# Mamba-style selective-scan mixer with token-shift feed-forward layers

A Trainium2 kernel in raw Bass, and a series of changes to it. Each change is traced through the code, then its result is given.

The mixer walks each batch row in chunks of 256 tokens, and each chunk in 32 visits, one per block of 128 channels and group of four states; a visit has two halves of two states, numbered p = 0 to 63. For each half ACT writes the decay exponentials into one of three one-bank PSUM buffers `ps_da` and raises `s_da`. DVE scans them, in place for even p and for the visits in `ALL_IN_PSUM`, otherwise into the SBUF buffer `hp`, and raises `s_sc`; DVE (`times_c`, `s_m2`) or Pool multiplies the states by C, and PE turns the products onto `ps_y`. Before ACT refills a bank it waits for `s_sc`, or in `keep_psum` for `s_m2` or `s_m2x`, and saves the last state. In the visits that `before_visit` names, 6 and 22, the first half's exponentials are issued at the end of the visit before.

## The inputs

The reference program's inputs, by name, type and shape:

~~~text
L0_attn_inp: float32 [4, 2048, 512]
L0_attn_W_in: float32 [512, 2048]
L0_attn_conv_w: float32 [4, 1, 1024]
L0_attn_conv_b: float32 [1024]
L0_attn_W_x: float32 [1024, 32]
L0_attn_W_dt: float32 [1024, 1024]
L0_attn_b_dt: float32 [1024]
L0_attn_W_out: float32 [1024, 512]
L0_attn_A: float32 [1024, 16]
L0_attn_D: float32 [1024]
L0_ffn_W_r: float32 [512, 512]
L0_ffn_W_k: float32 [512, 512]
L0_ffn_W_v: float32 [512, 512]
L0_ffn_mu_r: float32 [512]
L0_ffn_mu_k: float32 [512]
~~~

## The kernel

This version passes the check below. Parts that the changes do not touch are left out, as marked.

~~~python
from contextlib import ExitStack
import concourse.bass as bass
from concourse import mybir
F32 = mybir.dt.float32
F32R = mybir.dt.float32r
ALU = mybir.AluOpType
ACT = mybir.ActivationFunctionType
P = 128
BATCH, SEQ, DM = 4, 2048, 512
DI, DS, KC = 1024, 16, 4
EPS = 1e-5
NB = DM // P
ND = DI // P
PAD_L, PAD_R = 1, 2
FT = 512
FJ = FT // P
FC = SEQ // FT
NX = FC
T = 256
TJ = T // P
TH = T + PAD_L + PAD_R
MC = SEQ // T
SG = 4
SD = 2
NG = DS // SG
NU = NG * ND
NC = 4
NX2 = 2
NH = 8
NM = 4
NL = 4
NA = 3
NP = 2
ROW = SEQ + PAD_L + PAD_R
def ffn_phase(nc, name, x_in, w_r, w_k, w_v, mu_r, mu_k, out, ahead, hT_pad=None):
# ... lines 36 to 38 left out
    with ExitStack() as ctx:
        def sb(n, shape, dt=F32):
            return ctx.enter_context(nc.sbuf_tensor(f"{name}_{n}", shape, dt))
        def sem(n):
            return ctx.enter_context(nc.semaphore(f"{name}_{n}"))
# ... lines 44 to 76 left out
        ps_kr = [ctx.enter_context(nc.psum_tensor(f"{name}_ps_kr{n}", [P, 512], F32)) for n in range(2)]
        ps_v = [ctx.enter_context(nc.psum_tensor(f"{name}_ps_v{n}", [P, 512], F32)) for n in range(FJ)]
        ps_t = [ctx.enter_context(nc.psum_tensor(f"{name}_ps_t{n}", [P, 512], F32)) for n in range(2)]
# ... lines 80 to 126 left out
        W_ORDER = (1, 0, 2)
        def groups(nth, of=range(NB)):
            return [(NB * nth + o, W_ORDER[nth], o) for o in of]
        def over_chunks(eng, prologue, body):
            if prologue:
                prologue()
            for b in range(BATCH - 1):
                for c in range(FC):
                    body(b, c, FC * b + c, 0)
            for c in range(FC):
                body(BATCH - 1, c, FC * (BATCH - 1) + c, FC - c)
# ... lines 138 to 215 left out
            def prologue():
                power(0, 0)
                first_shift()
                power(0, 1)
                shift(1, 1)
                power(0, 2)
            def body(b, c, i, left):
                if left == 0 or left > 2:
                    shift(i + 2, c % 2)
                if mixer:
                    power(1, norms_before_2(i, left))
                if left == 0 or left > 3:
                    power(0, norms_before_2(i, left) + 1 if mixer else i + 3)
            over_chunks(pool, prologue, body)
        @block.scalar
        def _(act):
# ... lines 232 to 268 left out
            def copy_r(i, tiles):
                if not (isinstance(i, int) and i == 0):
                    act.wait_ge(s_x1, FJ * i)
                for j in tiles:
                    act.wait_ge(s_kr, 2 * NB * i + NB + j + 1)
                    nc.scalar.activation(rt[:, j, :], ps_kr[j % 2][:, :], ACT.Tanh, scale=0.5).then_inc(s_kre, 1)
            def second_norm(i, c):
                act.wait_ge(s_nb, i + 1)
                for j in range(FJ):
                    nc.scalar.activation(h2[:, j, :], x[c][:, j, :], ACT.Identity, bias=shift2[:, j:j + 1],
                                         scale=rstd[:, 1, j:j + 1]).then_inc(s_h2, 1)
            def add_second_norm(i, c):
                for j in range(FJ):
# ... lines 282 to 284 left out
            def copy_h2T(i, blocks):
                for f in blocks:
                    act.wait_ge(s_t2, NB * i + f + 1)
                    nc.scalar.activation(h2T[:, f, 0:FT], ps_t[f % 2][:, :], ACT.Copy).then_inc(s_t2c, 1)
            def prologue():
                act.wait_ge(s_id, 3)
                copy_weights(0)
                copy_xhT(0, 0, True)
                first_high_xk()
                copy_weights(1, range(2))
                copy_k(0, range(2))
                high_xr(0)
                copy_weights(1, range(2, NB))
                copy_k(0, range(2, NB))
                copy_weights(2)
                copy_xhT(1, 1, False)
                copy_r(0, range(2))
                high_xk(1)
                copy_r(0, range(2, FJ))
                high_xr(1)
            def body(b, c, i, left):
                if left == 0 or left > 2:
                    copy_xhT(i + 2, c % 2, c + 2 == FC)
                if left == 0 or left > 1:
                    copy_k(i + 1)
                if mixer:
                    second_norm(i, c)
                if left == 0 or left > 1:
                    copy_r(i + 1, range(2))
                if mixer:
                    if left != 1:
                        add_second_norm(i, c)
                    act.wait_ge(s_ht, 2 * BATCH * 16 + 16 * i)
                    copy_h2T(i, range(2))
                if left == 0 or left > 2:
                    high_xk(i + 2)
                if left == 0 or left > 1:
                    copy_r(i + 1, range(2, FJ))
                if mixer:
                    copy_h2T(i, range(2, NB))
                if left == 0 or left > 2:
                    high_xr(i + 2)
            over_chunks(act, prologue, body)
        @block.vector
        def _(dve):
            V = nc.vector
            def moments(src, j):
                V.bn_stats(out=stats[:, j, :], in_=src[:, j, :]).then_inc(s_st, 1)
            def statistics(which, k):
# ... lines 334 to 340 left out
                dve.wait_ge(s_rs, k + 1)
            def norm(which, src, dst, k, done, before):
                for j in range(FJ):
                    moments(src, j)
# ... lines 345 to 373 left out
            def split_k(i):
                for d in range(NB):
                    dve.wait_ge(s_relu, NB * i + d + 1)
                    V.tensor_tensor(ka_lo[:, d, :], ka[:, d, :], ka_hi[:, d, :].bitcast(F32),
                                    ALU.subtract).then_inc(s_ka, 1)
            def centre(half):
                for c in range(2 * half, 2 * half + 2):
                    dve.wait_ge(s_mean, c + 1)
# ... lines 382 to 451 left out
        def _(pe):
            M = nc.tensor
# ... lines 454 to 531 left out
            def prologue():
                pe.wait_ge(s_id, 3)
                turn_weights(0)
                turn1(0)
                turn_weights(1, range(2))
                k_products(0, range(2))
                turn_weights(1, range(2, NB))
                k_products(0, range(2, NB))
                turn_weights(2)
                turn1(1)
                r_products(0)
            def w_in_means(half):
                for c in range(2 * half, 2 * half + 2):
                    if half:
# ... lines 546 to 550 left out
            def body(b, c, i, left):
                if mixer and left == 1:
                    pe.wait_ge(s_wi, 16 * 2)
                    pe.wait_ge(s_mw, 1)
                    pe.wait_ge(s_kre, 2 * NB * BATCH * FC)
                    w_in_means(0)
                v_products(i, c)
                if mixer and left == 1:
                    w_in_means(1)
                if left == 0 or left > 2:
                    turn1(i + 2)
                if left == 0 or left > 1:
                    k_products(i + 1)
                    r_products(i + 1, range(2))
                if mixer:
                    turn2(i, range(2))
                if left == 0 or left > 1:
                    r_products(i + 1, range(2, FJ))
                if mixer:
                    turn2(i, range(2, NB))
            over_chunks(pe, prologue, body)
def bcast(ap, n):
    return ap.unsqueeze(1).to_broadcast([ap.shape[0], n, ap.shape[1]])
def mixer_phase(nc, hT_pad, xs_in, ahead, w_dt, w_out, w_k, mu_r, mu_k, bc_dram, out):
    xs_v = xs_in.rearrange("b (c j p) d -> (b c) p j d", c=MC, p=P)
    out_v = out.rearrange("b (c j p) d -> (b c) p j d", c=MC, p=P)
    LAST = BATCH * MC - 1
    with ExitStack() as ctx:
        def sb(n, shape):
            return ctx.enter_context(nc.sbuf_tensor(f"mx_{n}", shape, F32))
        def sem(n):
            return ctx.enter_context(nc.semaphore(f"mx_{n}"))
# ... lines 583 to 594 left out
        bs = sb("bs", [P, NG, SG, T])
        cs = sb("cs", [P, NG, SG, T])
        bc = sb("bc", [2 * DS, T])
        dbu = sb("dbu", [P, NM, SG, T])
        hc = sb("hc", [P, NC, SD, T])
        hx = sb("hx", [P, NX2, SD, T])
        hp = sb("hp", [P, NH, SG - SD, T])
        xo = sb("xo", [P, TJ, DM])
        yt = sb("yt", [P, 2, T])
        ps_y = [ctx.enter_context(nc.psum_tensor(f"mx_ps_y{n}", [P, 512], F32)) for n in range(2)]
        ps_c = ctx.enter_context(nc.psum_tensor("mx_ps_c", [P, 512], F32))
        ps_da = [ctx.enter_context(nc.psum_tensor(f"mx_ps_da{n}", [P, SD, T], F32)) for n in range(NA)]
        ps_m = [ctx.enter_context(nc.psum_tensor(f"mx_ps_m{n}", [P, 512], F32)) for n in range(NP)]
        s_id = sem("ident_made")
        s_wv = ahead.s_wv
        s_wdt = sem("w_dt_loaded")
        s_wo = sem("w_out_loaded")
        s_ht = [ahead.s_h0, sem("hT_loaded1")]
        s_pi = sem("input_in_psum")
# ... lines 614 to 637 left out
        s_m2x = sem("second_psum_states_times_c")
        s_rcx = sem("second_psum_states_summed")
        s_kdx = sem("second_psum_state_kept")
        s_pr = sem("sbuf_states_times_c")
        s_rc = sem("psum_states_summed")
        s_r = sem("sbuf_states_summed")
        s_zc = sem("z_copied")
        s_zs = sem("z_silu")
        s_yt = sem("y_token_major_copied")
        s_yd = sem("skip_in_psum")
        s_yb = sem("y_turned_back")
        s_g = sem("gated")
        s_x = sem("xs_loaded")
        s_bz = sem("bc_cleared")
        s_ri = sem("residual_in_psum")
        s_o = sem("out_ready")
        s_out = ahead.s_x2
        block = ctx.enter_context(nc.Block())
        IN_AT = [NG * b - NU - 9 for b in range(ND)]
        GATE_AT = [NG * b - 11 for b in range(ND)]
        BC_AT, CLEAR = [-10], -1
        DU_AT = [NG * b - 2 for b in range(ND)]
        SB = ND // 2
        DT_AT = [NG * b - 8 for b in range(ND)]
        U_SILU_AT = [SB * NG * k - NU + 5 for k in range(ND // SB)]
        Z_SILU_AT = [SB * NG * k + 5 for k in range(ND // SB)]
        YT_AT = [NG * b + NG + 5 for b in range(ND)]
        BACK_AT = [NG * b + NG + 5 for b in range(ND)]
        YG_AT = [NG * b + NG + 6 for b in range(ND)]
        OUT_AT = [NU - 6, NU - 2, NU + 2, NU + 10, NU + 13, NU + 14, NU + 15, NU + 18]
        OUT_PARTS = len(OUT_AT) // TJ
        LAST_OUT_AT = [24, 26]
        RES_AT = [NU - 7, NU + 12]
        EVAC_AT = [NU + 12, NU + 20]
        TAPS, ZCOPY, COPY = 1, 1, 2
        RELU, EXP, LOG, ADD = 2, 2, 3, 5
        KEEP_LAG, SUMC_LAG, SUM_LAG = 1, 3, 4
        TIMES = list(range(0, NU - NG, 2)) + list(range(NU - NG, NU))
        TIMES_AT = [n + 4 if n < NU - NG else n + 3 for n in TIMES]
        EARLIEST = IN_AT[0]
        DA_BANK = [p % NA for p in range(2 * NU - 1)] + [1]
        ALL_IN_PSUM = (10, 11, 26, 27)
        NE = len(ALL_IN_PSUM)
        def before_visit(n):
            return any(n % NU == (at + 1) % NU for at in Z_SILU_AT)
        def in_psum(p):
            return p % 2 == 0 or p % (2 * NU) // 2 in ALL_IN_PSUM
        def extra(n):
            return sum(m < n for m in ALL_IN_PSUM)
        def step_to(n):
            k = 1
            while n - k in ALL_IN_PSUM:
                k += 1
            return k
# ... lines 692 to 695 left out
        def is0(i):
            return isinstance(i, int) and i == 0
        def due(units, n, i, lag=0):
            shifts = [s for s in (2, 1, 0, -1) if not isinstance(i, int) or 0 <= i + s <= LAST]
            return [(b, s) for s in shifts for b, at in enumerate(units) if at + lag == n - NU * s]
        def due_before(units, n, lag=0):
            return [(b, c) for c in (1, 0) for b, at in enumerate(units) if at + lag + NU * c == n]
        def due_after(units, n, lag=0):
            return [b for b, at in enumerate(units) if at + lag == NU + n]
        def y_sum(b):
            return ps_y[b % 2][:, 0:T]
        def m_bank(b):
            return ps_m[b % 2]
        def in_bank(b):
            return ps_m[(b + 1) % 2]
        def over_chunks(eng, prologue, body, epilogue=None):
            if prologue:
                prologue()
            for c in range(MC):
                body(c, c % 2, c == 0)
            with eng.Fori(1, BATCH - 1) as b:
                for c in range(MC):
                    body(MC * b + c, c % 2, c == 0)
            for c in range(MC):
                body(MC * (BATCH - 1) + c, c % 2, c == 0)
            if epilogue:
                epilogue()
        @block.sync
        def _(sp):
            def load_hT(b, c, par):
                sp.dma_start(hT[par][:, :, :], hT_pad[:, :, bass.ds(ROW * b + T * c, TH)]).then_inc(s_ht[par], 16)
            def spread(g, dst, done, first):
                rows = bc_dram[first + SG * g:first + SG * (g + 1), :].rearrange("s t -> (s t)")
                sp.dma_start(dst[:, g].rearrange("p s t -> p (s t)"),
                             rows.unsqueeze(0).to_broadcast([P, SG * T])).then_inc(done[g], 16)
            def store_bc(i):
                sp.wait_ge(s_bc, 16 * (i + 1))
                sp.dma_start(bc_dram[:, :], bc[:, :]).then_inc(s_bcd, 16)
            def store_out(i):
                sp.wait_ge(s_o, TJ * (i + 1))
                sp.dma_start(out_v[i], xo[:, :, :]).then_inc(s_out, 16)
            def chunk(i, par, b_next, c_next):
# ... lines 738 to 780 left out
            for c in range(MC - 1):
                chunk(MC * (BATCH - 1) + c, c % 2, BATCH - 1, c + 2)
            sp.wait_ge(s_pz, ND * (LAST + 1))
            sp.dma_start(ahead.tokens(0), out.rearrange("b (c j p) d -> (b c) p j d", c=FC, p=P)[0]).then_inc(ahead.s_x0, 16)
            sp.dma_start(ahead.tokens(1), w_k.rearrange("(o p) c -> p o c", p=P)).then_inc(ahead.s_wk, 16)
            for n, m in enumerate((mu_r, mu_k)):
                sp.dma_start(ahead.mu[:, n, :], m.rearrange("(o p) -> p o", p=P),
                             allow_slow_non_contiguous=True).then_inc(ahead.s_mu, 16)
            store_out(LAST - 1)
            sp.wait_ge(s_out, 16 * LAST)
            sp.dma_start(xo[:, :, :], xs_v[LAST]).then_inc(s_x, 16)
            store_out(LAST)
        @block.gpsimd
        def _(pool):
            G = nc.gpsimd
            G.memset(ident[:, :], 0.0).then_inc(s_id, 1)
            pool.wait_ge(s_id, 1)
            G.affine_select(out=ident[:, :], in_=ident[:, :], compare_op=ALU.not_equal, fill=1.0,
                            base=0, pattern=[[-1, P]], channel_multiplier=1).then_inc(s_id, 1)
            def add_log(c, b):
                d = dl[:, b % NL, :]
                pool.wait_ge(s_sp, ND * c + (b + 1))
                G.tensor_tensor(d, d, en[:, b % 2, :], ALU.add).then_inc(s_dl, 1)
            def times_b(i, n, k):
# ... lines 805 to 812 left out
                G.tensor_tensor(dbu[:, n % NM:n % NM + k].rearrange("p n s t -> p (n s) t"),
                                bs[:, g:g + k].rearrange("p n s t -> p (n s) t"),
                                bcast(du[:, b % 2, :], k * SG), ALU.mult).then_inc(s_m1, k)
            def times_c(c, n):
                if not in_psum(2 * n + 1):
                    times_c_sbuf(c, n)
            def times_c_sbuf(c, n):
# ... lines 820 to 825 left out
                pool.wait_ge(s_st, NU * c + (n + k))
                G.tensor_tensor(h, h, cs[:, g:g + k, SD:SG, :], ALU.mult).then_inc(s_pr, k - 1 + step_to(n))
            def delta_u(c, cp, b):
                pool.wait_ge(s_dl, ND * c + b + 1)
                G.tensor_tensor(du[:, b % 2, :], dl[:, b % NL, :], u[:, cp, b, :], ALU.mult).then_inc(s_du, 1)
            def prologue():
                for n in range(EARLIEST, 0):
                    for b, c in due_before(DT_AT, n, ADD):
                        add_log(c, b)
                    for b, c in due_before(DU_AT, n):
                        delta_u(c, c, b)
            def body(i, par, first):
                for n in range(NU):
                    if is0(i) and n < 2:
                        times_b(i, n, 1)
                    elif n % 2 == 0:
                        times_b(i, n, 2)
                    for bb, s in due(DU_AT, n, i):
                        delta_u(i + s, (par + s) % 2, bb)
                    for m, s in due(TIMES_AT, n, i):
                        times_c(i + s, TIMES[m])
                    for bb, s in due(DT_AT, n, i, ADD):
                        add_log(i + s, bb)
            def epilogue():
                for n in range(NU):
                    for m in due_after(TIMES_AT, n):
                        times_c(LAST, TIMES[m])
            over_chunks(pool, prologue, body, epilogue)
        @block.scalar
        def _(act):
            A = nc.scalar
            def first_tap(c, cp, b):
                act.wait_ge(s_pi, ND * c + (b + 1))
                if not (isinstance(c, int) and c < 2):
                    act.wait_ge(s_du, ND * (c - 2) + (b + 1))
                A.activation(u[:, cp, b, :], in_bank(b)[:, 0:T], ACT.Identity, bias=cb[:, b:b + 1],
                             scale=cw[:, 0, b:b + 1]).then_inc(s_c0, 1)
            def silu_u(c, cp, k):
                q = u[:, cp, SB * k:SB * (k + 1), :]
                act.wait_ge(s_cq, ND * c + SB * (k + 1))
                A.activation(q, q, ACT.Silu).then_inc(s_u, SB)
            def copy_y(c, b):
                act.wait_ge(s_r, NU * c + NG * (b + 1))
                A.activation(yt[:, b % 2, :], y_sum(b), ACT.Copy).then_inc(s_yt, 1)
            def skip(c, cp, b):
                act.wait_ge(s_u, ND * (c + 1))
                act.wait_ge(s_yt, ND * c + (b + 1))
                A.activation(y_sum(b), u[:, cp, b, :], ACT.Copy, scale=d_sb[:, b:b + 1]).then_inc(s_yd, 1)
            def copy_z(c, cp, b):
                act.wait_ge(s_pz, ND * c + (b + 1))
                if b == 0 and not (isinstance(c, int) and c < 2):
                    act.wait_ge(s_po, TJ * (c - 1))
                A.activation(gy[:, cp, b, :], m_bank(b)[:, 0:T], ACT.Copy).then_inc(s_zc, 1)
            def silu_z(c, cp, k):
                q = gy[:, cp, SB * k:SB * (k + 1), :]
                act.wait_ge(s_zc, ND * c + SB * (k + 1))
                A.activation(q, q, ACT.Silu).then_inc(s_zs, SB)
            def residual(c, j):
# ... lines 884 to 886 left out
                else:
                    act.wait_ge(s_o, TJ * c + j)
                A.activation(ps_c[:, :], xo[:, j, :], ACT.Copy).then_inc(s_ri, 1)
            def copy_out(c, j):
                act.wait_ge(s_po, TJ * c + (j + 1))
                A.activation(xo[:, j, :], ps_c[:, :], ACT.Copy).then_inc(s_o, 1)
            def clear_bc(c):
                if not (isinstance(c, int) and c < 2):
                    act.wait_ge(s_o, TJ * (c - 1))
                A.activation(ps_c[0:2 * DS, 0:T], w_x_sb[0:2 * DS, :, :].rearrange("p k n -> p (k n)"), ACT.Copy,
                             scale=0.0).then_inc(s_bz, 1)
            def copy_bc(c):
                act.wait_ge(s_pb, c + 1)
                if not is0(c):
                    act.wait_ge(s_bcd, 16 * c)
                A.activation(bc[:, :], ps_c[0:2 * DS, 0:T], ACT.Copy).then_inc(s_bc, 16)
            def relu(c, b):
                act.wait_ge(s_pd, ND * c + (b + 1))
                if not (is0(c) and b < 2):
                    act.wait_ge(s_dl, ND * c + (b - 1))
                A.activation(en[:, b % 2, :], m_bank(b)[:, 0:T], ACT.Abs, bias=bdt[:, b:b + 1]).then_inc(s_abs, 1)
                A.activation(dl[:, b % NL, :], m_bank(b)[:, 0:T], ACT.Relu, bias=bdt[:, b:b + 1]).then_inc(s_rl, 1)
            def exp_neg(c, b):
                act.wait_ge(s_abs, ND * c + (b + 1))
                A.activation(en[:, b % 2, :], en[:, b % 2, :], ACT.Exp, scale=-1.0).then_inc(s_en, 1)
            def log(c, b):
                act.wait_ge(s_en, ND * c + (b + 1))
                A.activation(en[:, b % 2, :], en[:, b % 2, :], ACT.Ln, bias=1.0).then_inc(s_sp, 1)
            def keep(c, n):
                if in_psum(2 * n + 1):
                    return
                b, g = divmod(n, NG)
                act.wait_ge(s_sc, 2 * (NU * c + n + 1))
                A.activation(hst[:, b, SG * g + SD:SG * (g + 1)], hp[:, n % NH, :, T - 1], ACT.Copy).then_inc(s_st, step_to(n))
            def before(p):
                return max(q for q in range(p - 2 * NU, p) if DA_BANK[q % (2 * NU)] == DA_BANK[p])
            def bank_scanned(i, p):
                if not is0(i) or before(p) >= 0:
                    act.wait_ge(s_sc, 2 * NU * i + (before(p) + 1))
            def keep_psum(i, p):
                m = before(p)
                if is0(i) and m < 0:
                    return
                n = m // 2
                b, g = divmod(n % NU, NG)
                if m % 2 == 0:
                    act.wait_ge(s_m2, NU * i + (n + 1))
                    A.activation(hst[:, b, SG * g:SG * g + SD], ps_da[DA_BANK[p]][:, :, T - 1], ACT.Copy).then_inc(s_kd, 1)
                    act.wait_ge(s_kd, NU * i + (n + 1))
                else:
                    act.wait_ge(s_m2x, NE * i + extra(n) + 1)
                    A.activation(hst[:, b, SG * g + SD:SG * (g + 1)], ps_da[DA_BANK[p]][:, :, T - 1], ACT.Copy).then_inc(s_kdx, 1)
                    act.wait_ge(s_kdx, NE * i + extra(n) + 1)
            def decay(i, p):
                if in_psum(before(p)):
                    keep_psum(i, p)
                else:
                    bank_scanned(i, p)
                n, half = divmod(p, 2)
                b, g = divmod(n, NG)
                for k in range(SD):
                    s = SG * g + SD * half + k
                    ins = A.activation(ps_da[DA_BANK[p]][:, k, :], dl[:, b % NL, :], ACT.Exp, scale=a_sb[:, b, s:s + 1])
                ins.then_inc(s_da, 1)
            def prologue():
                act.wait_ge(s_wv, 16 * 6)
                A.preload_act_table_set("silu_and_others")
                for n in range(EARLIEST, 0):
                    for b, c in due_before(BC_AT, n + 1, COPY):
                        copy_bc(c)
                    for b, c in due_before(IN_AT, n, TAPS):
                        if not (b == 0 and c == 1):
                            first_tap(c, c, b)
                    if n == DT_AT[0] + RELU:
                        A.preload_act_table_set("natural_log_exp_and_others")
                    for b, c in due_before(DT_AT, n, RELU):
                        relu(c, b)
                        if b == 0:
                            exp_neg(c, b)
                            log(c, b)
                            first_tap(1, 1, 0)
                    for b, c in due_before(GATE_AT, n, ZCOPY):
                        copy_z(c, c, b)
                    for b, c in due_before(BC_AT, n, CLEAR):
                        clear_bc(c)
                    for b, c in due_before(DT_AT, n, EXP):
                        if b > 0:
                            exp_neg(c, b)
                    for b, c in due_before(DT_AT, n, LOG):
                        if b > 0:
                            log(c, b)
                    if due_before(Z_SILU_AT, n):
                        A.preload_act_table_set("silu_and_others")
                    for k, c in due_before(U_SILU_AT, n):
                        silu_u(c, c, k)
                    for k, c in due_before(Z_SILU_AT, n):
                        silu_z(c, c, k)
                    if due_before(Z_SILU_AT, n):
                        A.preload_act_table_set("natural_log_exp_and_others")
            def body(i, par, first):
                for n in range(NU):
                    b, g = divmod(n, NG)
                    if g == 0:
                        act.wait_ge(s_dl, ND * i + b + 1)
                    for half in range(2):
                        if before_visit(n) and half == 0:
                            continue
                        decay(i, 2 * n + half)
                        if half == 0 or before_visit(n):
                            for bb, s in due(DT_AT, n, i, RELU):
                                relu(i + s, bb)
                            for bb, s in due(IN_AT, n, i, TAPS):
                                first_tap(i + s, (par + s) % 2, bb)
                            for bb, s in due(YT_AT, n, i):
                                copy_y(i + s, bb)
                                skip(i + s, (par + s) % 2, bb)
                    if n >= KEEP_LAG:
                        keep(i, n - KEEP_LAG)
                    elif not is0(i):
                        keep(i - 1, NU + n - KEEP_LAG)
                    if before_visit(n + 1):
                        decay(i, 2 * n + 2)
                    for bb, s in due(GATE_AT, n, i, ZCOPY):
                        copy_z(i + s, (par + s) % 2, bb)
                    for bb, s in due(BC_AT, n, i, CLEAR):
                        clear_bc(i + s)
                    for bb, s in due(BC_AT, n, i, COPY):
                        copy_bc(i + s)
                    for j, s in due(EVAC_AT, n, i):
                        copy_out(i + s, j)
                    for j, s in due(RES_AT, n, i):
# ... lines 1018 to 1027 left out
                        for k, s in due(U_SILU_AT, n, i):
                            silu_u(i + s, (par + s) % 2, k)
                        A.preload_act_table_set("natural_log_exp_and_others")
            def epilogue():
                for n in range(NU):
                    if n < KEEP_LAG:
                        keep(LAST, NU + n - KEEP_LAG)
                    for b in due_after(YT_AT, n):
                        copy_y(LAST, b)
                        skip(LAST, LAST % 2, b)
            over_chunks(act, prologue, body, epilogue)
        @block.vector
        def _(dve):
            V = nc.vector
            def weights():
                dve.wait_ge(s_wv, 16 * 6)
            def conv(c, cp, b, step):
                q = u[:, cp, b, :]
                if step == 1:
# ... lines 1047 to 1049 left out
                V.scalar_tensor_tensor(out=q, in0=in_bank(b)[:, step:step + T], scalar=cw[:, step, b:b + 1],
                                       in1=q, op0=ALU.mult, op1=ALU.add).then_inc(s_cq if step == KC - 1 else s_cv, 1)
            def gated(c, cp, b):
                q = gy[:, cp, b, :]
                dve.wait_ge(s_zs, ND * c + (b + 1))
                dve.wait_ge(s_yb, ND * c + (b + 1))
                V.tensor_tensor(q, y_sum(b), q, ALU.mult).then_inc(s_g, 1)
            def last_residual(j):
                dve.wait_ge(s_po, TJ * LAST + (j + 1))
                dve.wait_ge(s_x, 16 * (LAST + 1))
                V.tensor_tensor(xo[:, j, :], ps_m[j][:, :], xo[:, j, :], ALU.add).then_inc(s_o, 1)
            def scan(i, n, half, k, first):
                b, g = divmod(n, NG)
                p = 2 * n + half
                if k == 0:
                    dve.wait_ge(s_da, 2 * NU * i + (p + 1))
                s = SD * half + k
                da = ps_da[DA_BANK[p]][:, k, :]
                ins = V.tensor_tensor_scan(da if in_psum(p) else hp[:, n % NH, k, :], da, dbu[:, n % NM, s, :],
                                           0.0 if first else hst[:, b, SG * g + s:SG * g + s + 1], ALU.mult, ALU.add)
                if k == SD - 1:
                    ins.then_inc(s_sc, 1)
            def times_c(i, n):
                b, g = divmod(n, NG)
                dve.wait_ge(s_sc, 2 * NU * i + (2 * n + 1))
                if b == 0:
                    dve.wait_ge(s_cl[g], 16 * (i + 1))
                if not (is0(i) and n < NC):
                    dve.wait_ge(s_rc, NU * i + (n - NC + 1))
                V.tensor_tensor(hc[:, n % NC, :, :], ps_da[DA_BANK[2 * n]][:, :, :], cs[:, g, 0:SD, :],
                                ALU.mult).then_inc(s_m2, 1)
            def times_c_second(i, n):
                g, e = n % NG, extra(n)
                dve.wait_ge(s_sc, 2 * NU * i + (2 * n + 2))
                if not (is0(i) and e < NX2):
                    dve.wait_ge(s_rcx, NE * i + (e - NX2 + 1))
                V.tensor_tensor(hx[:, e % NX2, :, :], ps_da[DA_BANK[2 * n + 1]][:, :, :], cs[:, g, SD:SG, :],
                                ALU.mult).then_inc(s_m2x, 1)
            def prologue():
                weights()
                for n in range(EARLIEST, 0):
                    for b, c in due_before(IN_AT, n, TAPS):
                        for step in range(1, KC):
                            conv(c, c, b, step)
            def finish(i, par, n):
                for b, s in due(YG_AT, n, i):
                    gated(i + s, (par + s) % 2, b)
            def taps(i, par, n, step):
                for b, s in due(IN_AT, n, i, TAPS):
                    conv(i + s, (par + s) % 2, b, step)
            def body(i, par, first):
                for n in range(NU):
                    if not first:
                        dve.wait_ge(s_st, NU * i + last_in_sbuf(n - NU) + 1)
                        if n == 0:
                            dve.wait_ge(s_kd, NU * i - 2)
                        if n == NU - 2:
                            dve.wait_ge(s_kd, NU * i)
                        if n in ALL_IN_PSUM[:1]:
                            dve.wait_ge(s_kdx, NE * i)
                    dve.wait_ge(s_m1, NU * i + (n + 1))
                    if not (is0(i) and n < NH):
                        dve.wait_ge(s_r, NU * i + last_in_sbuf(n - NH) + 1)
                    scan(i, n, 0, 0, first)
                    if n - 1 in ALL_IN_PSUM:
                        times_c_second(i, n - 1)
                    scan(i, n, 0, 1, first)
                    if before_visit(n):
                        times_c(i, n)
                    scan(i, n, 1, 0, first)
                    taps(i, par, n, 1)
                    if not before_visit(n):
                        times_c(i, n)
                    taps(i, par, n, 2)
                    scan(i, n, 1, 1, first)
                    finish(i, par, n)
                    taps(i, par, n, 3)
            def epilogue():
                for n in range(NU):
                    for b in due_after(YG_AT, n):
                        gated(LAST, LAST % 2, b)
                for j in range(TJ):
                    last_residual(j)
            over_chunks(dve, prologue, body, epilogue)
        @block.tensor
        def _(pe):
            M = nc.tensor
            def input_product(c, cp, b):
                if is0(c):
                    if b >= 2:
# ... lines 1140 to 1142 left out
                if b == 0:
                    pe.wait_ge(s_ht[cp], 8 * (c - cp) + 16)
                for f in range(NB):
                    ins = M.matmul(in_bank(b)[:, 0:TH], w_in_sb[:, f, b * P:(b + 1) * P], hT[cp][:, f, :],
                                   start=(f == 0), stop=(f == NB - 1))
                ins.then_inc(s_pi, 1)
            def gate_product(c, cp, b):
                if isinstance(c, int) and c == LAST and b > 0:
                    pe.wait_ge(s_rl, ND * c + b - 1)
# ... lines 1152 to 1156 left out
                ins.then_inc(s_pz, 1)
            def bc_product(c, cp):
                pe.wait_ge(s_bz, c + 1)
                pe.wait_ge(s_u, ND * (c + 1))
                for k in range(ND):
                    ins = M.matmul(ps_c[0:2 * DS, 0:T], w_x_sb[:, k, :], u[:, cp, k, :],
                                   start=False, stop=(k == ND - 1), skip_group_check=True)
                ins.then_inc(s_pb, 1)
            def dt_product(c, cp, b):
                pe.wait_ge(s_zc, ND * c + (b + 1))
                pe.wait_ge(s_u, ND * (c + 1))
                for k in range(ND):
                    ins = M.matmul(m_bank(b)[:, 0:T], w_dt_sb[:, k, b * P:(b + 1) * P], u[:, cp, k, :],
                                   start=(k == 0), stop=(k == ND - 1))
                ins.then_inc(s_pd, 1)
            def out_product(c, cp, j, bs):
                if bs[0] == 0:
                    pe.wait_ge(s_ri, TJ * c + (j + 1))
                pe.wait_ge(s_g, ND * c + (bs[-1] + 1))
                for b in bs:
# ... lines 1177 to 1180 left out
            def last_out_product(j, bs):
                if bs[0] == 0:
                    pe.wait_ge(s_rl, ND * (LAST + 1))
                pe.wait_ge(s_g, ND * LAST + (bs[-1] + 1))
                for b in bs:
                    ins = M.matmul(ps_m[j][:, :], gy[:, LAST % 2, b, j * P:(j + 1) * P], w_out_sb[:, b, :],
                                   start=(b == 0), stop=(b == ND - 1), skip_group_check=True)
                if bs[-1] == ND - 1:
                    ins.then_inc(s_po, 1)
            def turn_onto(b, pair, first):
                for k in range(SD):
                    for j in range(TJ):
                        ins = M.matmul(y_sum(b)[:, j * P:(j + 1) * P], pair[:, k, j * P:(j + 1) * P], ident[:, :],
                                       is_transpose=True, start=(first and k == 0 and j == 0), stop=False,
                                       skip_group_check=True)
                return ins
            def sum_psum_states(c, n):
                b, g = divmod(n, NG)
                if g == 0 and not (is0(c) and b < 2):
                    pe.wait_ge(s_g, ND * c + (b - 1))
                pe.wait_ge(s_m2, NU * c + (n + 1))
                turn_onto(b, hc[:, n % NC], g == 0).then_inc(s_rc, 1)
            def sum_states(c, n):
                b = n // NG
                if n in ALL_IN_PSUM:
                    e = extra(n)
                    pe.wait_ge(s_m2x, NE * c + e + 1)
                    turn_onto(b, hx[:, e % NX2], False).then_inc(s_rcx, 1)
                else:
                    pe.wait_ge(s_pr, NU * c + (n + 1))
                    turn_onto(b, hp[:, n % NH], False).then_inc(s_r, step_to(n))
            def turn_back(c, b):
                pe.wait_ge(s_yd, ND * c + (b + 1))
                for j in range(TJ):
                    ins = M.matmul(y_sum(b)[:, j * P:(j + 1) * P], yt[:, b % 2, j * P:(j + 1) * P], ident[:, :],
                                   is_transpose=True, start=False, stop=(j == TJ - 1), skip_group_check=True)
                ins.then_inc(s_yb, 1)
            def prologue():
                for n in range(EARLIEST, 0):
                    for b, c in due_before(DT_AT, n):
                        pe.wait_ge(s_wdt, 16)
                        dt_product(c, c, b)
                    for b, c in due_before(GATE_AT, n):
                        gate_product(c, c, b)
                    for b, c in due_before(IN_AT, n):
                        if not (b == 0 and c == 1):
                            input_product(c, c, b)
                    if n == DT_AT[0]:
                        input_product(1, 1, 0)
                    for b, c in due_before(BC_AT, n):
                        pe.wait_ge(s_wv, 16 * 6)
                        bc_product(c, c)
                pe.wait_ge(s_id, 2)
                pe.wait_ge(s_wo, 16)
            def body(i, par, first):
                for n in range(NU):
                    if isinstance(i, int) and i == LAST and n in LAST_OUT_AT:
                        k = LAST_OUT_AT.index(n)
                        for j in range(TJ):
                            last_out_product(j, range(2 * k, 2 * k + 2))
                    for part, s in due(OUT_AT, n, i):
                        if isinstance(i, int) and i + s == LAST:
                            continue
                        j, k = divmod(part, OUT_PARTS)
                        out_product(i + s, (par + s) % 2, j, range(ND // OUT_PARTS * k, ND // OUT_PARTS * (k + 1)))
                    for b, s in due(BC_AT, n, i):
                        bc_product(i + s, (par + s) % 2)
                    for b, s in due(DT_AT, n, i):
                        dt_product(i + s, (par + s) % 2, b)
                    for b, s in due(GATE_AT, n, i):
                        gate_product(i + s, (par + s) % 2, b)
                    for b, s in due(IN_AT, n, i):
                        input_product(i + s, (par + s) % 2, b)
                    if n >= SUM_LAG:
                        sum_states(i, n - SUM_LAG)
                    elif not is0(i):
                        sum_states(i - 1, NU + n - SUM_LAG)
                    if n >= SUMC_LAG:
                        sum_psum_states(i, n - SUMC_LAG)
                    elif not is0(i):
                        sum_psum_states(i - 1, NU + n - SUMC_LAG)
                    for b, s in due(BACK_AT, n, i):
                        turn_back(i + s, b)
            def epilogue():
                for n in range(BACK_AT[-1] + 1 - NU):
                    if n < SUM_LAG:
                        sum_states(LAST, NU + n - SUM_LAG)
                    if n < SUMC_LAG:
                        sum_psum_states(LAST, NU + n - SUMC_LAG)
                    for b in due_after(BACK_AT, n):
                        turn_back(LAST, b)
                    if n == 2:
                        for j in range(TJ):
                            last_out_product(j, range(4, 6))
                    if n == 4:
                        for j in range(TJ):
                            last_out_product(j, range(6, 7))
                for j in range(TJ):
                    last_out_product(j, range(7, 8))
            over_chunks(pe, prologue, body, epilogue)
class Ahead:
    def __init__(self, nc, ctx, w_in, conv_w, conv_b, w_x, b_dt, d_vec, a_mat):
        def sb(n, shape):
            return ctx.enter_context(nc.sbuf_tensor(f"mx_{n}", shape, F32))
        def sem(n):
            return ctx.enter_context(nc.semaphore(f"mx_{n}"))
# ... lines 1287 to 1316 left out
def program(nc, inp, w_in, conv_w, conv_b, w_x, w_dt, b_dt, w_out, a_mat, d_vec, w_r, w_k, w_v, mu_r, mu_k, out):
    xs = nc.dram_tensor("xs_scratch", (BATCH, SEQ, DM), F32).ap()
    x2 = nc.dram_tensor("x2_scratch", (BATCH, SEQ, DM), F32).ap()
    hT_pad = nc.dram_tensor("hT_scratch", (P, NB, BATCH * ROW), F32).ap()
    bc_dram = nc.dram_tensor("bc_scratch", (2 * DS, T), F32).ap()
# ... lines 1322 to 1326 left out
_INS = ["L0_attn_inp", "L0_attn_W_in", "L0_attn_conv_w", "L0_attn_conv_b", "L0_attn_W_x", "L0_attn_W_dt",
        "L0_attn_b_dt", "L0_attn_W_out", "L0_attn_A", "L0_attn_D", "L0_ffn_W_r", "L0_ffn_W_k", "L0_ffn_W_v",
        "L0_ffn_mu_r", "L0_ffn_mu_k"]
def kernel(**inputs):
# ... lines 1331 to 1335 left out
    for name in _INS:
        a = np.ascontiguousarray(inputs[name])
        arrays[f"in_{name}"] = a
        args.append(nc.dram_tensor(f"in_{name}", a.shape, mybir.dt.from_np(a.dtype), kind="ExternalInput").ap())
    args.append(nc.dram_tensor("out_dram", (BATCH, SEQ, DM), F32, kind="ExternalOutput").ap())
# ... lines 1341 to 1344 left out
~~~

## The check

Each version is built for the chip and then run in the instruction-level simulator with its race detector on. The run must end, and the outputs must be finite and agree with the reference within bounds. A version can fail by a data race (a PSUM bank conflict among them), a semaphore race, a deadlock, NaN or inf, wrong values, a read of memory that it has not written, or a refusal by the build. The simulator fills memory that was never written with NaN and refuses most reads of bytes that still belong to an earlier tile.

## Change 1, to the kernel above

~~~diff
--- before.py
+++ after.py
@@ -1114,12 +1114,9 @@
                     if n - 1 in ALL_IN_PSUM:
                         times_c_second(i, n - 1)
                     scan(i, n, 0, 1, first)
-                    if before_visit(n):
-                        times_c(i, n)
                     scan(i, n, 1, 0, first)
                     taps(i, par, n, 1)
-                    if not before_visit(n):
-                        times_c(i, n)
+                    times_c(i, n)
                     taps(i, par, n, 2)
                     scan(i, n, 1, 1, first)
                     finish(i, par, n)
~~~

The DVE body now calls times_c(i, n) in every visit after the second half's first scan and taps step 1, where visits named by before_visit used to call it before that scan. Two things are to be checked: whether scan(i, n, 1, 0) can get its s_da count without times_c(i, n) having run, and whether ps_da[DA_BANK[2 * n]] stays unwritten until the later times_c reads it.

`Z_SILU_AT` is [5, 21], so the visits that change are 6 and 22. There `scan(i, n, 1, 0, first)` waits for `s_da` counts 64i + 14 and 64i + 46, brought by the exponentials of p = 13 and p = 45. before(13) is 10 and before(45) is 42, both even, so `keep_psum` waits for `s_m2` >= 32i + 6 and 32i + 22. Those are the increments of `times_c` in visits 5 and 21, which DVE issues one visit earlier. Neither scan needs the `times_c` that now stands behind it.

The halves p = 12 and 44 lie in banks 0 and 2. The scans now ahead of `times_c` read p = 13 and 45, in banks 1 and 0, and write `hp`, since 6 and 22 are not in `ALL_IN_PSUM`; taps step 1 has no block due in visits 6 and 22, since `IN_AT` plus `TAPS` falls on multiples of four. The next exponentials into banks 0 and 2 are p = 15 and 47. Their `keep_psum` waits for `s_m2` >= 32i + 7 and 32i + 23, which are the moved calls' own increments. ACT therefore touches neither bank until `times_c` has read it.

Verdict: it passes the check.

Result: the version passed the check.

## Change 2, to the kernel above

~~~diff
--- before.py
+++ after.py
@@ -989,10 +989,16 @@
                     if g == 0:
                         act.wait_ge(s_dl, ND * i + b + 1)
                     for half in range(2):
-                        if before_visit(n) and half == 0:
-                            continue
-                        decay(i, 2 * n + half)
-                        if half == 0 or before_visit(n):
+                        p = 2 * n + half
+                        if in_psum(before(p)):
+                            keep_psum(i, p)
+                        else:
+                            bank_scanned(i, p)
+                        for k in range(SD):
+                            s = SG * g + SD * half + k
+                            ins = A.activation(ps_da[DA_BANK[p]][:, k, :], dl[:, b % NL, :], ACT.Exp, scale=a_sb[:, b, s:s + 1])
+                        ins.then_inc(s_da, 1)
+                        if half == 0:
                             for bb, s in due(DT_AT, n, i, RELU):
                                 relu(i + s, bb)
                             for bb, s in due(IN_AT, n, i, TAPS):
~~~

The ACT body's half loop writes the exponentials of both halves inline in every visit, without the before_visit skip, and runs the due relu, first_tap and copy_y work after half 0. Two things are to be checked: whether each half's exponentials are written once per chunk, so that s_da agrees with scan's wait, and whether ps_da[DA_BANK[2 * n]] is left alone from that write until times_c reads it.

The body still has `if before_visit(n + 1):` with `decay(i, 2 * n + 2)` after the half loop. `Z_SILU_AT` is [5, 21], so visits 5 and 21 end by writing p = 12 and p = 44. The new loop no longer skips half 0, so visits 6 and 22 write the same p again. Each writing increments `s_da`, which gives 66 per chunk, while scan waits for `2 * NU * i + (p + 1)`, that is 64 per chunk.

In chunk 0 the half p = 12 lies in bank 0, and before(12) is 9, which is odd and outside `ALL_IN_PSUM`. Both writings therefore wait in `bank_scanned` for `s_sc` >= 10. That count was already met at the first, so it orders nothing behind it: the second Exp into `ps_da[0][:, 0, :]` races with the first.

Two equal writes in ACT's queue alone would do a chip no harm. But the scan of p = 12 needs only `s_da` >= 13, which the first writing supplies, and can work in place in bank 0 while ACT rewrites it. The surplus count appears only after this second writing, so the race is met first.

Verdict: it fails with a data race.

Result: the version failed with a data race.

~~~text
RaceCondition: Single-core race (core 0)
WRITE(mx_ps_da0) without proper synchronization with prior op WRITE(mx_ps_da0) which is Activation instruction #638, but this WRITE is only synchronized with Activation instructions through #634.
Prior Instruction I-10419 : ACT Activation wait:S[mx_scanned]>=10 out=[dt.float32@mx_ps_da0_set:[[512, 128], [1, 256]]] in=[dt.float32@mx_dl_set+256:[[1024, 128], [1, 256]], 0, dt.float32@mx_a_set+24:[[128, 128], [1, 1]], 0] func=ActivationFunctionType.Exp 
Current Instruction I-10428 : ACT Activation wait:S[mx_scanned]>=10 out=[dt.float32@mx_ps_da0_set:[[512, 128], [1, 256]]] in=[dt.float32@mx_dl_set+256:[[1024, 128], [1, 256]], 0, dt.float32@mx_a_set+24:[[128, 128], [1, 1]], 0] func=ActivationFunctionType.Exp 
~~~

## Change 3, on top of change 1

This one passes the check and is taken as given; a later change starts from it.

~~~diff
--- before.py
+++ after.py
@@ -601,6 +601,7 @@
         hp = sb("hp", [P, NH, SG - SD, T])
         xo = sb("xo", [P, TJ, DM])
         yt = sb("yt", [P, 2, T])
+        d_diag = sb("d_diag", [P, ND, P])
         ps_y = [ctx.enter_context(nc.psum_tensor(f"mx_ps_y{n}", [P, 512], F32)) for n in range(2)]
         ps_c = ctx.enter_context(nc.psum_tensor("mx_ps_c", [P, 512], F32))
         ps_da = [ctx.enter_context(nc.psum_tensor(f"mx_ps_da{n}", [P, SD, T], F32)) for n in range(NA)]
@@ -676,10 +677,8 @@
         TIMES_AT = [n + 4 if n < NU - NG else n + 3 for n in TIMES]
         EARLIEST = IN_AT[0]
         DA_BANK = [p % NA for p in range(2 * NU - 1)] + [1]
-        ALL_IN_PSUM = (10, 11, 26, 27)
+        ALL_IN_PSUM = (4, 5, 20, 21)
         NE = len(ALL_IN_PSUM)
-        def before_visit(n):
-            return any(n % NU == (at + 1) % NU for at in Z_SILU_AT)
         def in_psum(p):
             return p % 2 == 0 or p % (2 * NU) // 2 in ALL_IN_PSUM
         def extra(n):
@@ -937,17 +936,6 @@
                     act.wait_ge(s_m2x, NE * i + extra(n) + 1)
                     A.activation(hst[:, b, SG * g + SD:SG * (g + 1)], ps_da[DA_BANK[p]][:, :, T - 1], ACT.Copy).then_inc(s_kdx, 1)
                     act.wait_ge(s_kdx, NE * i + extra(n) + 1)
-            def decay(i, p):
-                if in_psum(before(p)):
-                    keep_psum(i, p)
-                else:
-                    bank_scanned(i, p)
-                n, half = divmod(p, 2)
-                b, g = divmod(n, NG)
-                for k in range(SD):
-                    s = SG * g + SD * half + k
-                    ins = A.activation(ps_da[DA_BANK[p]][:, k, :], dl[:, b % NL, :], ACT.Exp, scale=a_sb[:, b, s:s + 1])
-                ins.then_inc(s_da, 1)
             def prologue():
                 act.wait_ge(s_wv, 16 * 6)
                 A.preload_act_table_set("silu_and_others")
@@ -989,10 +977,16 @@
                     if g == 0:
                         act.wait_ge(s_dl, ND * i + b + 1)
                     for half in range(2):
-                        if before_visit(n) and half == 0:
-                            continue
-                        decay(i, 2 * n + half)
-                        if half == 0 or before_visit(n):
+                        p = 2 * n + half
+                        if in_psum(before(p)):
+                            keep_psum(i, p)
+                        else:
+                            bank_scanned(i, p)
+                        for k in range(SD):
+                            s = SG * g + SD * half + k
+                            ins = A.activation(ps_da[DA_BANK[p]][:, k, :], dl[:, b % NL, :], ACT.Exp, scale=a_sb[:, b, s:s + 1])
+                        ins.then_inc(s_da, 1)
+                        if half == 0:
                             for bb, s in due(DT_AT, n, i, RELU):
                                 relu(i + s, bb)
                             for bb, s in due(IN_AT, n, i, TAPS):
@@ -1004,8 +998,6 @@
                         keep(i, n - KEEP_LAG)
                     elif not is0(i):
                         keep(i - 1, NU + n - KEEP_LAG)
-                    if before_visit(n + 1):
-                        decay(i, 2 * n + 2)
                     for bb, s in due(GATE_AT, n, i, ZCOPY):
                         copy_z(i + s, (par + s) % 2, bb)
                     for bb, s in due(BC_AT, n, i, CLEAR):
~~~

## Change 4, to the kernel above

~~~diff
--- before.py
+++ after.py
@@ -601,6 +601,7 @@
         hp = sb("hp", [P, NH, SG - SD, T])
         xo = sb("xo", [P, TJ, DM])
         yt = sb("yt", [P, 2, T])
+        d_diag = sb("d_diag", [P, ND, P])
         ps_y = [ctx.enter_context(nc.psum_tensor(f"mx_ps_y{n}", [P, 512], F32)) for n in range(2)]
         ps_c = ctx.enter_context(nc.psum_tensor("mx_ps_c", [P, 512], F32))
         ps_da = [ctx.enter_context(nc.psum_tensor(f"mx_ps_da{n}", [P, SD, T], F32)) for n in range(NA)]
@@ -644,7 +645,7 @@
         s_zc = sem("z_copied")
         s_zs = sem("z_silu")
         s_yt = sem("y_token_major_copied")
-        s_yd = sem("skip_in_psum")
+        s_dd = sem("d_diagonals_ready")
         s_yb = sem("y_turned_back")
         s_g = sem("gated")
         s_x = sem("xs_loaded")
@@ -858,6 +859,7 @@
                 act.wait_ge(s_pi, ND * c + (b + 1))
                 if not (isinstance(c, int) and c < 2):
                     act.wait_ge(s_du, ND * (c - 2) + (b + 1))
+                    act.wait_ge(s_yb, ND * (c - 2) + (b + 1))
                 A.activation(u[:, cp, b, :], in_bank(b)[:, 0:T], ACT.Identity, bias=cb[:, b:b + 1],
                              scale=cw[:, 0, b:b + 1]).then_inc(s_c0, 1)
             def silu_u(c, cp, k):
@@ -867,10 +869,11 @@
             def copy_y(c, b):
                 act.wait_ge(s_r, NU * c + NG * (b + 1))
                 A.activation(yt[:, b % 2, :], y_sum(b), ACT.Copy).then_inc(s_yt, 1)
-            def skip(c, cp, b):
-                act.wait_ge(s_u, ND * (c + 1))
-                act.wait_ge(s_yt, ND * c + (b + 1))
-                A.activation(y_sum(b), u[:, cp, b, :], ACT.Copy, scale=d_sb[:, b:b + 1]).then_inc(s_yd, 1)
+            def d_diagonals():
+                act.wait_ge(s_id, 2)
+                for b in range(ND):
+                    ins = A.activation(d_diag[:, b, :], ident[:, :], ACT.Copy, scale=d_sb[:, b:b + 1])
+                ins.then_inc(s_dd, 1)
             def copy_z(c, cp, b):
                 act.wait_ge(s_pz, ND * c + (b + 1))
                 if b == 0 and not (isinstance(c, int) and c < 2):
@@ -969,6 +972,8 @@
                         copy_z(c, c, b)
                     for b, c in due_before(BC_AT, n, CLEAR):
                         clear_bc(c)
+                    if n == -1:
+                        d_diagonals()
                     for b, c in due_before(DT_AT, n, EXP):
                         if b > 0:
                             exp_neg(c, b)
@@ -989,17 +994,22 @@
                     if g == 0:
                         act.wait_ge(s_dl, ND * i + b + 1)
                     for half in range(2):
-                        if before_visit(n) and half == 0:
-                            continue
-                        decay(i, 2 * n + half)
-                        if half == 0 or before_visit(n):
+                        p = 2 * n + half
+                        if in_psum(before(p)):
+                            keep_psum(i, p)
+                        else:
+                            bank_scanned(i, p)
+                        for k in range(SD):
+                            s = SG * g + SD * half + k
+                            ins = A.activation(ps_da[DA_BANK[p]][:, k, :], dl[:, b % NL, :], ACT.Exp, scale=a_sb[:, b, s:s + 1])
+                        ins.then_inc(s_da, 1)
+                        if half == 0:
                             for bb, s in due(DT_AT, n, i, RELU):
                                 relu(i + s, bb)
                             for bb, s in due(IN_AT, n, i, TAPS):
                                 first_tap(i + s, (par + s) % 2, bb)
                             for bb, s in due(YT_AT, n, i):
                                 copy_y(i + s, bb)
-                                skip(i + s, (par + s) % 2, bb)
                     if n >= KEEP_LAG:
                         keep(i, n - KEEP_LAG)
                     elif not is0(i):
@@ -1034,7 +1044,6 @@
                         keep(LAST, NU + n - KEEP_LAG)
                     for b in due_after(YT_AT, n):
                         copy_y(LAST, b)
-                        skip(LAST, LAST % 2, b)
             over_chunks(act, prologue, body, epilogue)
         @block.vector
         def _(dve):
@@ -1209,8 +1218,9 @@
                 else:
                     pe.wait_ge(s_pr, NU * c + (n + 1))
                     turn_onto(b, hp[:, n % NH], False).then_inc(s_r, step_to(n))
-            def turn_back(c, b):
-                pe.wait_ge(s_yd, ND * c + (b + 1))
+            def turn_back(c, cp, b):
+                pe.wait_ge(s_yt, ND * c + (b + 1))
+                M.matmul(y_sum(b), d_diag[:, b, :], u[:, cp, b, :], start=True, stop=False, skip_group_check=True)
                 for j in range(TJ):
                     ins = M.matmul(y_sum(b)[:, j * P:(j + 1) * P], yt[:, b % 2, j * P:(j + 1) * P], ident[:, :],
                                    is_transpose=True, start=False, stop=(j == TJ - 1), skip_group_check=True)
@@ -1232,6 +1242,7 @@
                         bc_product(c, c)
                 pe.wait_ge(s_id, 2)
                 pe.wait_ge(s_wo, 16)
+                pe.wait_ge(s_dd, 1)
             def body(i, par, first):
                 for n in range(NU):
                     if isinstance(i, int) and i == LAST and n in LAST_OUT_AT:
@@ -1260,7 +1271,7 @@
                     elif not is0(i):
                         sum_psum_states(i - 1, NU + n - SUMC_LAG)
                     for b, s in due(BACK_AT, n, i):
-                        turn_back(i + s, b)
+                        turn_back(i + s, (par + s) % 2, b)
             def epilogue():
                 for n in range(BACK_AT[-1] + 1 - NU):
                     if n < SUM_LAG:
@@ -1268,7 +1279,7 @@
                     if n < SUMC_LAG:
                         sum_psum_states(LAST, NU + n - SUMC_LAG)
                     for b in due_after(BACK_AT, n):
-                        turn_back(LAST, b)
+                        turn_back(LAST, LAST % 2, b)
                     if n == 2:
                         for j in range(TJ):
                             last_out_product(j, range(4, 6))
~~~

The skip term moves from an ACT write into y_sum to a PE matmul of d_diag with u in turn_back, and the half loop writes all exponentials inline. Two things are to be checked: whether each half's exponentials are written once per chunk, so that s_da agrees with scan's wait, and whether turn_back's start=True matmul overwrites y_sum only after copy_y has read it.

Half 0 of visit 6 is p = 12, and two places now write it. The line `if before_visit(n + 1):` still calls `decay(i, 2 * n + 2)` at the end of visit 5, because `Z_SILU_AT` holds 5, and the inline loop of visit 6 begins with half 0 again. Visits 21 and 22 do the same with p = 44. So `s_da` rises 66 times per chunk where scan counts 64.

DA_BANK[12] is 0 and before(12) is 9, so in chunk 0 each of the two writings waits for `s_sc` >= 10, the scan of p = 9. The first writing has passed that count already. The second Exp of k = 0 then goes to the same 256 columns of `ps_da[0]` with no wait that covers the first: a write against a write. A chip can be harmed too, since `s_da` >= 13 already lets DVE scan p = 12 in place in bank 0, and ACT can write exponentials over it.

The other place holds: `turn_back` waits for `s_yt` >= 8c + b + 1, which `copy_y` increments when it has read `y_sum(b)`. The version breaks at bank 0 in visit 6.

Verdict: it fails with a data race.

Result: the version failed with a data race.

~~~text
RaceCondition: Single-core race (core 0)
WRITE(mx_ps_da0) without proper synchronization with prior op WRITE(mx_ps_da0) which is Activation instruction #646, but this WRITE is only synchronized with Activation instructions through #642.
Prior Instruction I-10428 : ACT Activation wait:S[mx_scanned]>=10 out=[dt.float32@mx_ps_da0_set:[[512, 128], [1, 256]]] in=[dt.float32@mx_dl_set+256:[[1024, 128], [1, 256]], 0, dt.float32@mx_a_set+24:[[128, 128], [1, 1]], 0] func=ActivationFunctionType.Exp 
Current Instruction I-10437 : ACT Activation wait:S[mx_scanned]>=10 out=[dt.float32@mx_ps_da0_set:[[512, 128], [1, 256]]] in=[dt.float32@mx_dl_set+256:[[1024, 128], [1, 256]], 0, dt.float32@mx_a_set+24:[[128, 128], [1, 1]], 0] func=ActivationFunctionType.Exp 
~~~

## Change 5, on top of change 3

~~~diff
--- before.py
+++ after.py
@@ -601,7 +601,6 @@
         hp = sb("hp", [P, NH, SG - SD, T])
         xo = sb("xo", [P, TJ, DM])
         yt = sb("yt", [P, 2, T])
-        d_diag = sb("d_diag", [P, ND, P])
         ps_y = [ctx.enter_context(nc.psum_tensor(f"mx_ps_y{n}", [P, 512], F32)) for n in range(2)]
         ps_c = ctx.enter_context(nc.psum_tensor("mx_ps_c", [P, 512], F32))
         ps_da = [ctx.enter_context(nc.psum_tensor(f"mx_ps_da{n}", [P, SD, T], F32)) for n in range(NA)]
@@ -677,8 +676,10 @@
         TIMES_AT = [n + 4 if n < NU - NG else n + 3 for n in TIMES]
         EARLIEST = IN_AT[0]
         DA_BANK = [p % NA for p in range(2 * NU - 1)] + [1]
-        ALL_IN_PSUM = (4, 5, 20, 21)
+        ALL_IN_PSUM = (10, 11, 26, 27)
         NE = len(ALL_IN_PSUM)
+        def before_visit(n):
+            return any(n % NU == (at + 1) % NU for at in Z_SILU_AT)
         def in_psum(p):
             return p % 2 == 0 or p % (2 * NU) // 2 in ALL_IN_PSUM
         def extra(n):
~~~

The change deletes the d_diag allocation, sets ALL_IN_PSUM back to 10, 11, 26 and 27, and defines before_visit again, while the exponentials stay inline in visit order. Two things are to be checked: whether the step_to, extra and last_in_sbuf counts meet every wait for that tuple, and whether keep_psum's waits on s_m2 and s_m2x can be met with the exponentials in that order.

For 10, 11, 26 and 27, `step_to` gives 3 at visits 12 and 28 and 1 at the other 26 SBUF visits: 32 per chunk. After SBUF visit m, `s_st` and `s_r` stand at 32c + m + 1, the form that the waits with `last_in_sbuf(...) + 1` ask for. Pool's pair 12 adds 1 + 3 to `s_pr`, 10 to 14, and visit 28 alone adds 3, 26 to 29. `copy_y` asks `s_r` for 12 and 28 at blocks 2 and 6; visits 12 and 28 bring 13 and 29. `extra` runs 0 to 3, matching four `s_m2x` increments per chunk.

For even m = 2n, `keep_psum` sits at p = 2n + 3, or for m = 60 and 62 at p = 0 and 2 of the next chunk, and waits for `times_c(i, n)`, which needs exponentials only through 2n + 1. For odd m = 2n + 1 it sits at p = 2n + 4 and waits for `times_c_second(i, n)`, which DVE issues in visit n + 1 behind the first scan of p = 2n + 2. Thus p = 24 needs only the first scan of p = 22, and p = 26 that of p = 24. Every wait looks back to exponentials that ACT has already issued, so no circle closes.

Verdict: it passes the check.

Result: the version passed the check.
